# A change to a kernel

A Trainium2 kernel in raw Bass. Each change is traced through the code before it is run; then its result is given, and at the end why.

## The inputs

From the reference program:

~~~python
kernel_name = 'mk_decoder_preln_d4_seqx_r8_8dcc5b'
~~~

The reference program's inputs, by name, type and shape:

~~~text
x: float32 [4, 512, 128]
ctx_1024: float32 [4, 77, 128]
mask_BxS2_bk0: bool [4, 77]
L0_attn_W_attn: float32 [128, 384]
L0_attn_b_attn: float32 [384]
L0_attn_W_proj: float32 [128, 128]
L0_attn_b_proj: float32 [128]
L0_attn_temperature: float32 [1]
L0_xattn_Wk: float32 [128, 128]
L0_xattn_Wv: float32 [128, 128]
L0_xattn_bv: float32 [128]
L0_xattn_Wq: float32 [128, 128]
L0_xattn_bq: float32 [128]
L0_xattn_Wo: float32 [128, 128]
L0_xattn_bo: float32 [128]
L0_ffn_gate_w: float32 [16, 128]
L0_ffn_gate_bias: float32 [16]
L0_ffn_Wg: float32 [16, 64, 128]
L0_ffn_Wu: float32 [16, 64, 128]
L0_ffn_Wd: float32 [16, 128, 64]
L0_ffn_Ws_g: float32 [128, 128]
L0_ffn_Ws_u: float32 [128, 128]
L0_ffn_Ws_d: float32 [128, 128]
L1_attn_wq: float32 [128, 128]
L1_attn_wk: float32 [128, 128]
L1_attn_wv: float32 [128, 128]
L1_attn_wo: float32 [128, 128]
L1_attn_bo: float32 [128]
L1_xattn_w_sim: float32 [384]
L1_xattn_b_sim: float32 [1]
L1_xattn_W_qv: float32 [512, 128]
L1_xattn_b_qv: float32 [128]
L1_ffn_router_w: float32 [64, 128]
L1_ffn_e_bias: float32 [64]
L1_ffn_gate_w: float32 [64, 128, 64]
L1_ffn_up_w: float32 [64, 128, 64]
L1_ffn_down_w: float32 [64, 64, 128]
L1_ffn_sh_gate_w: float32 [128, 256]
L1_ffn_sh_up_w: float32 [128, 256]
L1_ffn_sh_down_w: float32 [256, 128]
L2_attn_W: float32 [128, 384]
L2_xattn_rms_scale: float32 [128]
L2_xattn_q_w: float32 [4, 128, 32]
L2_xattn_kv_w: float32 [2, 1, 128, 32]
L2_xattn_out_w: float32 [4, 32, 128]
L2_ffn_Wq: float32 [16, 128, 64]
L2_ffn_Wk: float32 [16, 128, 64]
L2_ffn_Wv: float32 [16, 8, 128, 64]
L2_ffn_Wo: float32 [16, 8, 64, 128]
L2_ffn_Wsel_v: float32 [16, 8, 128]
L2_ffn_Wsel_o: float32 [16, 8, 128]
L2_ffn_ln1_g: float32 [128]
L2_ffn_ln1_b: float32 [128]
L2_ffn_ln2_g: float32 [128]
L2_ffn_ln2_b: float32 [128]
L2_ffn_W1: float32 [128, 512]
L2_ffn_b1: float32 [512]
L2_ffn_W2: float32 [512, 128]
L2_ffn_b2: float32 [128]
L3_attn_Wq: float32 [128, 128]
L3_attn_Wk: float32 [128, 128]
L3_attn_Wv: float32 [128, 128]
L3_xattn_w_q: float32 [128, 1024]
L3_xattn_w_k: float32 [128, 1024]
L3_xattn_w_v: float32 [128, 1024]
L3_xattn_w_o: float32 [1024, 128]
L3_ffn_gate_w: bfloat16 [32, 128]
L3_ffn_bias: float32 [32]
L3_ffn_W1: bfloat16 [32, 128, 64]
L3_ffn_W3: bfloat16 [32, 128, 64]
L3_ffn_W2: bfloat16 [32, 64, 128]
L3_ffn_sw1: bfloat16 [64, 128]
L3_ffn_sw3: bfloat16 [64, 128]
L3_ffn_sw2: bfloat16 [128, 64]
~~~

## The kernel

This version passes the check below. Parts that the changes do not touch are left out, as marked.

~~~python
import math
from contextlib import ExitStack
import numpy as np
import concourse.bass as bass
from concourse import mybir
STAGES = tuple(range(10))
B, S, D = 4, 512, 128
P = 128
TPB = S // P
NT = B * TPB
N = B * S
L = 77
# ... lines 13 to 41 left out
        self.nc, self.T, self.dve, self.src = nc, T, dve, src
# ... lines 43 to 57 left out
def layernorm(nc, T, src, dst, dstT, loads=(), load_sem=None, more=(), more_sem=None, begun=(), times=None, aside=None, columns=None, eps=1e-5, zeros=()):
# ... lines 59 to 134 left out
    T.used = []
class Stage:
    def __init__(self, nc, T, name):
        self.nc, self.T, self.name, self.ctx, self.held, self.sems = nc, T, name, ExitStack(), ExitStack(), []
# ... lines 139 to 145 left out
    def sb(self, name, shape, dt=F32):
        return self.ctx.enter_context(self.nc.sbuf_tensor(f"{self.name}_{name}", shape, dt))
    def sem(self, name):
        self.sems.append(self.held.enter_context(self.nc.semaphore(f"{self.name}_{name}")))
        return self.sems[-1]
def l0_attention(nc, T, A):
# ... lines 152 to 159 left out
    STRIDE = HD + R * HD
    with Stage(nc, T, "l0a") as st:
# ... lines 162 to 172 left out
        ones = st.sb("ones", [P, G * STRIDE])
# ... lines 174 to 178 left out
        yT = st.sb("yT", [P, 2, S])
        loaded, prepared, ones_ready, x_biased = (st.sem(n) for n in ("loaded", "prepared", "ones_ready", "x_biased"))
        projected, taken, high, split_q, split_k, v_ready = (
            st.sem(n) for n in ("projected", "taken", "high", "split_q", "split_k", "v_ready"))
        scored, masked, expd, turned, copied_a, copied_v, pv_done, inverted, yT_ready, out_ready, added = (
            st.sem(n) for n in ("scored", "masked", "expd", "turned", "copied_a", "copied_v", "pv_done", "inverted", "yT_ready",
                                "out_ready", "added"))
        score_seen, off = st.sem("score_seen"), st.sem("off")
# ... lines 187 to 200 left out
        with nc.Block() as block:
            @block.vector
            def _(dve):
                link = chain(T, dve)
                def take_v(b):
                    dve.wait_ge(projected, PIECES * b + PIECES)
# ... lines 207 to 238 left out
                for k in range(QUADS + 4):
                    j = k - 3
                    if 0 <= j < QUADS and j % G == G - 1:
# ... lines 242 to 247 left out
                        nc.vector.tensor_tensor(yT[:, b % 2, tt * P:(tt + 1) * P], obank[:, 0:P], rinv[:, :], ALU.mult)\
                            .then_inc(yT_ready, 1)
# ... lines 250 to 271 left out
            def _(pool):
# ... lines 273 to 281 left out
                nc.gpsimd.memset(ones[:, :].rearrange("p (g c) -> p g c", c=STRIDE)[:, :, 0:HD], 1.0).then_inc(ones_ready, 1)
# ... lines 283 to 290 left out
            def _(act):
                def take(b, n):
                    g, kind = divmod(n, 2)
                    act.wait_ge(projected, PIECES * b + n + 1)
# ... lines 295 to 300 left out
                    if kind:
                        nc.scalar.activation(raw[:, n % 4, :], home(b, n)[:, :], ACT.Identity, bias=cols[:, G + g:G + g + 1])\
                            .then_inc(taken, 1)
                    else:
                        nc.scalar.activation(raw[:, n % 4, :], home(b, n)[:, :], ACT.Identity, bias=qbias[:, g:g + 1],
                                             scale=qscales[:, g:g + 1]).then_inc(taken, 1)
                def round_high(b, n):
                    g, kind = divmod(n, 2)
                    act.wait_ge(taken, 2 * G * b + n + 1)
# ... lines 310 to 346 left out
            def _(pe):
                def project(b, n):
                    if b >= 1:
                        if n:
                            pe.wait_ge(taken, 2 * G * b + n)
                        elif b == 1:
                            pe.wait_ge(taken, 2 * G)
                        else:
                            pe.wait_ge(added, b - 1)
                    elif n == 2 * G:
                        pe.wait_ge(taken, 1)
                    at = home(b, n)
                    if n < 2 * G:
                        g, kind = divmod(n, 2)
                        c = (kind * G + g) * P
                        out = nc.tensor.matmul(at[:, :], w[:, c:c + P], T.LNT[:, b * S:(b + 1) * S], start=True, stop=True)
                    else:
                        for t in range(TPB):
                            out = nc.tensor.matmul(at[:, t * D:(t + 1) * D], T.LNT[:, b * S + t * P:b * S + (t + 1) * P],
                                                   w[:, 2 * G * P:2 * G * P + D], start=True, stop=True)
                    out.then_inc(projected, 1)
                def score(k):
# ... lines 369 to 375 left out
                    else:
                        pe.wait_ge(taken, 2 * G)
# ... lines 378 to 383 left out
                def turn(j, r):
                    pe.wait_ge(expd, R * j + r + 1)
                    before = 2 * j + r // 2
                    if before:
                        pe.wait_ge(copied_v if r % 2 else copied_a, before)
                    for t in range(place(j)[1] + 1):
                        out = nc.tensor.transpose(tbank[r % 2][:, t * P:(t + 1) * P], pr[:, j % RING, r, t * P:(t + 1) * P],
                                                  T.ident[:, :])
                    out.then_inc(turned, 1)
                def weigh(j):
# ... lines 394 to 398 left out
                    if g == 0 and j // G >= 1:
                        pe.wait_ge(yT_ready, j // G)
# ... lines 401 to 415 left out
                for k in range(QUADS + 4):
# ... lines 417 to 426 left out
                    if k >= PER and k % PER == 3:
                        b = k // PER - 1
                        pe.wait_ge(yT_ready, TPB * b + TPB)
# ... lines 430 to 437 left out
def context_attention(nc, T, A, name, H, dk, HB, biased=False, rope=False, normed=False, keep_mask=False):
# ... lines 439 to 451 left out
    with Stage(nc, T, name) as st:
# ... lines 453 to 455 left out
        wo = st.sb("wo", [P, G, D])
        loaded = st.sem("loaded")
# ... lines 458 to 492 left out
        sems = ("prepared", "squared", "rooted", "cturned", "ct_ready", "projected", "taken_a", "taken_v", "scored", "dstep",
                "centred", "expd", "summed", "normal", "turned", "copied", "pv_done", "added", "rotated")
        prepared, squared, rooted, cturned, ct_ready, projected, taken_a, taken_v, scored, dstep, centred, expd, summed, normal, turned, \
            copied, pv_done, added, rotated = (st.sem(n) for n in sems)
# ... lines 497 to 501 left out
        with nc.Block() as block:
# ... lines 503 to 537 left out
            def _(pe):
                if normed:
                    pe.wait_ge(prepared, 1)
                    for b in range(B):
                        last = nc.tensor.transpose(T.bank[0][:, b * L:(b + 1) * L], cn[:, b, :], T.ident[0:L, 0:L])
# ... lines 543 to 547 left out
        with nc.Block() as block:
            @block.tensor
            def _(pe):
# ... lines 551 to 556 left out
                def project(b, n):
                    x = T.LNT[:, b * S:(b + 1) * S]
                    c = ctxT[:, b * L:(b + 1) * L]
                    at = b * NP + n
                    bank = pj[at % 2]
                    if at >= 2:
                        read_up_to(*divmod(at - 2, NP))
                    if n < R * G:
                        g, r = divmod(n, R)
                        last = nc.tensor.matmul(bank[:, :], wq[:, r, g, :], x, start=True, stop=True)
                    elif n < 2 * R * G:
                        g, r = divmod(n - R * G, R)
                        last = nc.tensor.matmul(bank[:, 0:L], wk[:, r, g, :], c, start=True, stop=True)
                    elif n < (2 * R + 1) * G:
                        last = nc.tensor.matmul(bank[:, 0:L], wv[:, n - 2 * R * G, :], c, start=True, stop=True)
                    else:
                        m = n - (2 * R + 1) * G
                        if m == 0:
                            read_up_to(b, n - 1)
                        r, g0 = divmod(m, G // VB)
                        for e in range(VB):
                            g = g0 * VB + e
                            last = nc.tensor.matmul(bank[0:L, e * D:(e + 1) * D], vT[r * dk:(r + 1) * dk, g, :],
                                                    wo[r * dk:(r + 1) * dk, g, :], start=True, stop=True)
                    last.then_inc(projected, 1)
                for b, n in START:
                    project(b, n)
                for i in range(NS + VLAG):
# ... lines 585 to 599 left out
                    if 0 <= j < NS:
# ... lines 601 to 603 left out
                        for e in range(HB):
                            last = nc.tensor.transpose(tbank[j % 2][0:L, e * P:(e + 1) * P], pr[:, j % RING, e, :],
                                                       T.ident[:, :])
# ... lines 607 to 620 left out
                    for b, n in pieces_at(i):
                        project(b, n)
# ... lines 623 to 637 left out
            def _(act):
# ... lines 639 to 642 left out
                def read(pieces):
                    for b, n in pieces:
                        if not by_dve[n]:
                            act.wait_ge(projected, b * NP + n + 1)
                            take(move, b, n).then_inc(taken_a, 1)
                read(START)
                for i in range(NS + TLAG):
                    if i < NS:
# ... lines 651 to 653 left out
                        nc.scalar.activation(pr[:, i % RING, :, :], sc[:, i % 2, :, :], ACT.Exp).then_inc(expd, 1)
# ... lines 655 to 669 left out
            def _(dve):
# ... lines 671 to 692 left out
                def read(pieces):
                    for b, n in pieces:
                        if by_dve[n]:
                            dve.wait_ge(projected, b * NP + n + 1)
# ... lines 697 to 748 left out
    def sb(self, name, shape):
        n = math.prod(shape[1:])
        at = [i for i, b in enumerate(self.buffers) if self.used[i] + n <= b.shape[1]][0]
        view = self.buffers[at][:, self.used[at]:self.used[at] + n]
        self.used[at] += n
        return view.rearrange("p (t e) -> p t e", e=shape[2]) if len(shape) == 3 else view
def expert_ffn(nc, T, A, name, E, K, route, NSH=1, half_weights=False, add_input=False, counted=False, followed=True):
    I = 64
    PAIRS = E // 2
    SLOTS = 4
# ... lines 759 to 762 left out
    with Stage(nc, T, name) as st:
# ... lines 764 to 782 left out
        w_whole = [st.sem(f"w_whole{i}") for i in range(SLOTS)] if half_weights else None
# ... lines 784 to 786 left out
        arrived = [st.sem(f"arrived{i}") for i in range(SLOTS)]
        w_high = [st.sem(f"w_high{i}") for i in range(SLOTS)]
        w_low = w_high if half_weights else [st.sem(f"w_low{i}") for i in range(SLOTS)]
        cw_here = [st.sem(f"cw_here{i}") for i in range(SLOTS)]
        cw_first = [st.sem(f"cw_first{c}") for c in range(B)]
        cw_stored = [st.sem(f"cw_stored{c}") for c in range(B)]
        loaded, widened, x_high, x_low, logits, scored, routed, cw_turned, cw_taken = (
            st.sem(n) for n in ("loaded", "widened", "x_high", "x_low", "logits", "scored", "routed", "cw_turned", "cw_taken"))
        up_done, gated, multiplied, hidden, hid_high, hid_low, down_done = (
            st.sem(n) for n in ("up_done", "gated", "multiplied", "hidden", "hid_high", "hid_low", "down_done"))
        taken, turned_back, closed = st.sem("taken"), st.sem("turned_back"), st.sem("closed")
        loads = [(router[:, :], A[f"{name}_router"]), (bias[:, :], A[f"{name}_bias"]),
                 (shared_raw[:, :, :], A[f"{name}_shared"])]
        if counted:
# ... lines 801 to 803 left out
            T.chosen, T.counts, T.count_bank = st.sem("chosen"), st.sem("counts"), T.bank[4]
            loads.append((tri[:, :], A["tri"]))
        T.router_bias = bias
# ... lines 807 to 829 left out
        with nc.Block() as block:
# ... lines 831 to 867 left out
            def _(pe):
# ... lines 869 to 913 left out
                def turn_back(c):
                    pe.wait_ge(taken, c + 1)
                    for t in range(TPB):
                        last = nc.tensor.transpose(acc[c][:, t * P:(t + 1) * P], outT[:, c * S + t * P:c * S + (t + 1) * P],
                                                   T.ident[:, :])
# ... lines 919 to 943 left out
                for c in range(B):
                    for t in range(TPB):
                        last = nc.tensor.transpose(turn_banks[c][0:E, t * P:(t + 1) * P], cw[:, c * TPB + t, :], T.ident[:, :])
# ... lines 947 to 961 left out
            def _(act):
# ... lines 963 to 980 left out
                def take(c):
                    act.wait_ge(closed, c + 1)
                    nc.scalar.activation(outT[:, c * S:(c + 1) * S], acc[c][:, :], ACT.Copy).then_inc(taken, 1)
# ... lines 984 to 1119 left out
def top_groups_then_experts(nc, T, rt, link, score, bias, NG, TG, K, fill):
    E = score.shape[2]
# ... lines 1122 to 1147 left out
        last = nc.vector.max(top[:, t, :], V[:, t, :])
# ... lines 1149 to 1153 left out
        last = nc.vector.match_replace(V[:, t, :], top[:, t, :], V[:, t, :], -3.0 * BIG)
    link(last)
    fill(part + 1)
def normalized(nc, rt, link, cw, scale, floor, clip, between=None):
    total = rt.sb("total", [P, NT])
    E = cw.shape[2]
# ... lines 1160 to 1188 left out
    expert_ffn(nc, T, A, "l1m", 64, 8, route, NSH=2)
def l3_moe(nc, T, A):
    E, CAP = 32, 2 * 512 * 4 // 32
    def route(nc, T, rt, dve, link, score, cw, shared_product):
        fill = fill_parts(shared_product, (0, 1))
        V = rt.sb("V", [P, NT, E])
        link(nc.vector.tensor_tensor(V, score[:, :, :], tiled(T.router_bias[:, :], NT), ALU.add))
        lower_top(nc, rt, link, V, 4, "expert", fill, 0)
        nc.vector.tensor_scalar(T.mask[:, :, :], V, -2.0 * BIG, None, ALU.is_lt).then_inc(T.chosen, 1)
        shared_product()
        chosen_scores(nc, link, V, score, cw)
        normalized(nc, rt, link, cw, 1.0, 1e-12, True, shared_product)
        shared_product()
        dve.wait_ge(T.counts, 1)
        counted = T.count_bank[:, :].rearrange("p (t e) -> p t e", e=E)
        link(nc.vector.scalar_tensor_tensor(cw[:, :, :], counted, float(CAP), cw[:, :, :], ALU.is_lt, ALU.mult))
    expert_ffn(nc, T, A, "l3m", 32, 4, route, half_weights=True, counted=True, followed=False)
def l1_attention(nc, T, A):
    H, HD = 16, 8
    KW = D + H
    with Stage(nc, T, "l1a") as st:
        wq = st.sb("wq", [P, D])
        wkv = st.sb("wkv", [P, 2 * D])
        wo = st.sb("wo", [P, D])
# ... lines 1213 to 1219 stand in the diff
        den = st.sb("den", [P, TPB, H])
# ... lines 1221 to 1229 stand in the diff
        k_psum = [T.bank[1 + i][:, :].rearrange("p (t c) -> p t c", t=2) for i in range(2)]
        o_psum = [T.bank[4 + i][:, 0:2 * KW].rearrange("p (t c) -> p t c", t=2) for i in range(2)]
# ... lines 1232 to 1303 stand in the diff
                    last.then_inc(mins, 1)
                def make_features(b):
# ... lines 1306 to 1316 stand in the diff
                    nc.vector.tensor_tensor(x, x, T.bank[7][:, :].rearrange("p (t c) -> p t c", t=TPB), ALU.add)\
                        .then_inc(added, 1)
                    dve.wait_ge(added, b + 1)
                    token_stats(nc, T, link, T.X[:, :, :], batch_tiles(b))
                nc.vector.memset(v[:, :, :, :], 1.0).then_inc(ones, 1)
                dve.wait_ge(loaded, 16 * len(loads))
                minima(0)
# ... lines 1324 to 1337 stand in the diff
                    last.then_inc(den_step, 1)
                    dve.wait_ge(den_step, b * 2 + 1)
                    nc.vector.reciprocal(den[:, :, :], den[:, :, :]).then_inc(den_step, 1)
                    dve.wait_ge(den_step, b * 2 + 2)
                    if b:
                        dve.wait_ge(y_turned, b)
                    for t in range(TPB):
                        last = nc.vector.tensor_tensor(y[:, t, :].rearrange("p (h d) -> p h d", h=H),
                                                       o_psum[t // 2][:, t % 2, 0:D].rearrange("p (h d) -> p h d", h=H),
                                                       spread(den[:, t, :], HD), ALU.mult)
# ... lines 1348 to 1355 stand in the diff
        cols = st.sb("cols", [P, 4])
        w = st.sb("w", [P, 4, D])
        bias = st.sb("bias", [P, D])
        c3 = st.sb("c3", [P, B * L])
        w2 = st.sb("w2", [P, P])
        drow = st.sb("drow", [P, B, L])
        sim = st.sb("sim", [P, 2, TPB, L])
        mx = st.sb("mx", [P, NT])
        rs = st.sb("rs", [P, NT])
        prT = st.sb("prT", [L, 2, S])
        hq = st.sb("hq", [P, 2, S])
        ehq = st.sb("ehq", [P, 2, S])
        row = st.sb("row", [1, 2, S])
        rowmax = st.sb("rowmax", [1, B])
        rowsum = st.sb("rowsum", [1, B])
        ecol = st.sb("ecol", [P, NT])
        w14 = st.sb("w14", [P, B, D])
        names = ("loaded", "prepared", "drow_done", "drow_ready", "sim_done", "centred", "expd", "normal", "turned",
                 "prT_ready", "hq_done", "hq_ready", "row_done", "rowmax_ready", "row_exp", "row_ready", "col_done",
                 "col_ready", "hc_done", "w_ready", "out_done", "added", "biased")
        loaded, prepared, drow_done, drow_ready, sim_done, centred, expd, normal, turned, prT_ready, hq_done, hq_ready, \
            row_done, rowmax_ready, row_exp, row_ready, col_done, col_ready, hc_done, w_ready, out_done, added, \
            biased = (st.sem(n) for n in names)
        loads = [(cols[:, :], A["l1c_cols"]), (w[:, :, :], A["l1c_w"]), (bias[:, :], A["l1c_bias"])]
        layernorm(nc, T, T.X[:, :, :], T.LNX[:, :, :], T.LNT[:, :], loads, loaded)
        with nc.Block() as block:
            @block.tensor
            def _(pe):
# ... lines 1384 to 1391 left out
                def attend(b):
# ... lines 1393 to 1395 left out
                    for t in range(TPB):
                        last = nc.tensor.transpose(T.bank[2][0:L, t * P:(t + 1) * P], sim[:, b % 2, t, :], T.ident[:, :])
# ... lines 1398 to 1400 left out
                    for t in range(TPB):
                        n = b * TPB + t
                        last = nc.tensor.matmul(T.bank[4][0:1, t * P:(t + 1) * P], mx[:, n:n + 1], T.ident[:, :],
# ... lines 1404 to 1409 left out
                def answer(b):
# ... lines 1411 to 1433 left out
                    last.then_inc(out_done, 1)
                def columns(b):
# ... lines 1436 to 1438 left out
                    for t in range(TPB):
                        last = nc.tensor.matmul(T.bank[5][:, t:t + 1], row[0:1, b % 2, t * P:(t + 1) * P],
                                                T.ident[0:1, 0:1], start=True, stop=True)
# ... lines 1442 to 1455 left out
            def _(act):
                def exponentials(b):
                    act.wait_ge(centred, b + 1)
                    nc.scalar.activation(sim[:, b % 2, :, :], sim[:, b % 2, :, :], ACT.Exp).then_inc(expd, 1)
                exponentials(0)
                for b in range(B):
# ... lines 1462 to 1464 left out
                    nc.scalar.activation(row[0:1, b % 2, :], T.bank[4][0:1, :], ACT.Exp, bias=rowmax[0:1, b:b + 1],
                                         accum_out=rowsum[0:1, b:b + 1]).then_inc(row_exp, 1)
                    if b + 1 < B:
                        exponentials(b + 1)
# ... lines 1469 to 1472 left out
            def _(dve):
# ... lines 1474 to 1498 left out
                def bring_rows(b):
# ... lines 1500 to 1509 left out
                    if b >= 2:
                        dve.wait_ge(out_done, b - 1)
# ... lines 1512 to 1518 left out
                def close(b):
                    dve.wait_ge(out_done, b + 1)
                    if b == 0:
                        dve.wait_ge(biased, 1)
                    x = T.X[:, b * TPB:(b + 1) * TPB, :]
                    nc.vector.tensor_tensor(x, x, T.bank[6][:, :].rearrange("p (t d) -> p t d", t=TPB), ALU.add)\
                        .then_inc(added, 1)
                    dve.wait_ge(added, b + 1)
                    token_stats(nc, T, link, T.X[:, :, :], batch_tiles(b))
                centre(0)
                normalize(0)
                for b in range(B + 1):
# ... lines 1531 to 1536 left out
                    if b:
                        close(b - 1)
# ... lines 1539 to 1542 left out
def l2_attention(nc, T, A, F):
    with Stage(nc, T, "l2a") as st:
# ... lines 1545 to 1549 left out
        names = ("loaded", "projected", "qk_ready", "scored", "max_ready", "expd", "v_scaled", "out_done",
                 "added", "v_step")
        loaded, projected, qk_ready, scored, max_ready, expd, v_scaled, out_done, added, v_step = (
            st.sem(n) for n in names)
# ... lines 1554 to 1556 left out
        with nc.Block() as block:
            @block.tensor
            def _(pe):
                def project(b):
                    x = T.LNT[:, b * S:(b + 1) * S]
                    if b:
                        pe.wait_ge(qk_ready, b)
                    for i in range(2):
                        nc.tensor.matmul(T.bank[i][:, :], w[:, i * D:(i + 1) * D], x, start=True, stop=True)
                    if b:
                        pe.wait_ge(v_scaled, b)
                    for t in range(TPB):
                        last = nc.tensor.matmul(T.bank[2][:, t * D:(t + 1) * D], x[:, t * P:(t + 1) * P], w[:, 2 * D:3 * D],
                                                start=True, stop=True)
                    last.then_inc(projected, 1)
# ... lines 1572 to 1579 left out
                project(0)
                scores(0)
                for b in range(B):
                    if b + 1 < B:
                        project(b + 1)
                        scores(b + 1)
                    if b == 0:
                        pe.wait_ge(F.normed, 1)
                        for c in range(B):
                            last = nc.tensor.transpose(T.bank[7][:, c * L:(c + 1) * L], F.cn[:, c, :], T.ident[0:L, 0:L])
# ... lines 1590 to 1599 left out
                    last.then_inc(out_done, 1)
            @block.scalar
            def _(act):
                def move(b):
                    act.wait_ge(projected, b + 1)
# ... lines 1605 to 1611 left out
                for b in range(B):
                    if b >= 2:
                        act.wait_ge(out_done, b - 1)
                    for t in range(TPB):
                        act.wait_ge(max_ready, b * TPB + t + 1)
                        nc.scalar.activation(e[:, b % 2, t, :], T.bank[3 + t][:, :], ACT.Exp, bias=nmx[:, b % 2, t:t + 1],
# ... lines 1618 to 1625 left out
            def _(dve):
                link = chain(T, dve)
                def add_output(b):
                    dve.wait_ge(out_done, b + 1)
# ... lines 1630 to 1640 left out
                for b in range(B):
# ... lines 1642 to 1650 left out
                    dve.wait_ge(projected, b + 1)
# ... lines 1652 to 1671 left out
def l2_attentions(nc, T, A):
    F = Shared()
    W = B * L
    with Stage(nc, T, "l2p") as st:
        F.wq, F.wk = st.sb("wq", [P, 2, P]), st.sb("wk", [P, 2, P])
        F.wv, F.wo = st.sb("wv", [P, P]), st.sb("wo", [P, D])
# ... lines 1678 to 1687 left out
        F.loaded, F.squared, F.eps_added, F.rooted, F.inverted, F.normed, F.turned, F.context_ready, F.scaled = (
            st.sem(n) for n in ("loaded", "squared", "eps_added", "rooted", "inverted", "normed", "turned", "context_ready", "scaled"))
        F.made, F.rotated, F.summed, F.taken = (st.sem(n) for n in ("made", "rotated", "summed", "taken"))
        F.loads = [(F.gain[:, :], A["l2x_gain"]), (F.wk[:, :, :], A["l2x_wk"]), (F.wv[:, :], A["l2x_wv"]),
                   (F.keep_bits[:, :, :], A["l2x_keep"]), (F.ktrig[:, :, :], A["l2x_ktrig"]), (F.wq[:, :, :], A["l2x_wq"]),
                   (F.wo[:, :], A["l2x_wo"]), (F.qtrig[:, :, :], A["l2x_qtrig"])]
        l2_attention(nc, T, A, F)
        l2_context(nc, T, A, F)
def l2_context(nc, T, A, F):
# ... lines 1697 to 1699 left out
    with Stage(nc, T, "l2x") as st:
# ... lines 1701 to 1705 left out
        names = ("projected", "read", "q_ready", "vo_made", "vo_taken", "scored", "filled", "maxed", "expd", "inverted", "normal", "turned",
                 "copied", "pv_done", "added")
        projected, read, q_ready, vo_made, vo_taken, scored, filled, maxed, expd, inverted, normal, turned, copied, pv_done, added = (
            st.sem(n) for n in names)
# ... lines 1710 to 1727 left out
        both = 1.0 + 1e-6
# ... lines 1729 to 1731 left out
        with nc.Block() as block:
            @block.tensor
            def _(pe):
                def project(b):
                    for i in range(2):
                        if b:
                            pe.wait_ge(read, 2 * (b - 1) + i + 1)
                        nc.tensor.matmul(pj[i][:, :], F.wq[:, i, :], T.LNT[:, b * S:(b + 1) * S], start=True, stop=True)\
                            .then_inc(projected, 1)
                project(0)
                for h in range(H):
                    rows = slice(h * HD, (h + 1) * HD)
                    for b in range(B):
                        last = nc.tensor.matmul(T.bank[2 + h][0:L, b * D:(b + 1) * D], F.vT[rows, b * L:(b + 1) * L], F.wo[rows, :],
                                                start=True, stop=True)
                    last.then_inc(vo_made, 1)
                project(1)
                for i in range(NT + VLAG):
# ... lines 1750 to 1757 left out
                    if i % TPB == 0 and TPB <= i < NT - TPB:
                        project(i // TPB + 1)
                    j = i - TLAG
                    if 0 <= j < NT:
# ... lines 1762 to 1766 left out
                        for h in range(H):
                            last = nc.tensor.transpose(tbank[j % 2][0:L, h * P:(h + 1) * P], pr[:, j % RING, h * L:(h + 1) * L],
                                                       T.ident[:, :])
# ... lines 1770 to 1782 left out
            def _(act):
# ... lines 1784 to 1787 left out
                for i in range(NT + TLAG):
                    if i < NT:
# ... lines 1790 to 1792 left out
                        for h in range(H):
                            cols = slice(h * L, (h + 1) * L)
                            out = nc.scalar.activation(pr[:, i % RING, cols], z[:, i % 2, cols], ACT.Exp, bias=nmx[:, i % RING, h:h + 1],
# ... lines 1796 to 1811 left out
            def _(dve):
                trailing = Trailing(nc, T, dve, T.X[:, :, :])
                def rotate(b):
                    for i in range(2):
                        dve.wait_ge(projected, 2 * b + i + 1)
# ... lines 1817 to 1864 left out
def l3_attention(nc, T, A, F):
    EPS = 1e-9
    with Stage(nc, T, "l3a") as st:
# ... lines 1868 to 1877 left out
        names = ("loaded", "projected", "taken", "scored", "first", "centred", "expd", "normal", "turned", "zT_ready",
                 "out_done", "added", "eps_ready")
        loaded, projected, taken, scored, first, centred, expd, normal, turned, zT_ready, out_done, added, eps_ready = (
            st.sem(n) for n in names)
        loads = [(w[:, :], A["l3a_w"]), (tril[:, :, :], A["tril"])]
        made, moved = st.sem("made"), st.sem("moved")
        folded = folding(F)
        layernorm(nc, T, T.X[:, :, :], T.LNX[:, :, :], T.LNT[:, :], loads, loaded, more=F.loads, more_sem=F.loaded)
        with nc.Block() as block:
            @block.tensor
            def _(pe):
                def fold(n):
# ... lines 1890 to 1898 left out
                    elif kind == "keys_in" or kind == "values_out":
                        rows = slice(c * 64, (c + 1) * 64)
                        w_, m_ = (F.wqT, F.k) if kind == "keys_in" else (F.wo, F.v)
                        pe.wait_ge(moved, F.ready[n] + 1)
                        out = nc.tensor.matmul(bank[:, 0:B * L], w_[rows, a, :], m_[rows, a, :], start=True, stop=True)
                    else:
                        pe.wait_ge(moved, F.ready[n] + 1)
                        for e in range(c, min(c + 4, CHUNKS)):
                            wide = min(P, F.HL - e * P)
                            out = nc.tensor.transpose(bank[0:wide, (e - c) * P:(e - c + 1) * P],
                                                      F.vt[:, a, e * P:e * P + wide], T.ident[:, :])
# ... lines 1910 to 1914 left out
                for b in range(B):
                    for i in range(3):
                        n = 3 * b + i
                        if n >= 6:
                            pe.wait_ge(taken, n - 5)
# ... lines 1920 to 1927 left out
                        last.then_inc(projected, 1)
                        if n >= 4:
                            fold_some(n - 4)
                pe.wait_ge(taken, 3 * B)
# ... lines 1932 to 1941 left out
                for t in range(TPB):
# ... lines 1943 to 1949 left out
                    for b in range(B):
# ... lines 1951 to 1953 left out
                        for j in range(t + 1):
                            last = nc.tensor.transpose(T.bank[4 + n % 2][:, j * P:(j + 1) * P], z[:, b, j * P:(j + 1) * P],
                                                       T.ident[:, :])
# ... lines 1957 to 1963 left out
                    last.then_inc(out_done, 1)
            @block.scalar
            def _(act):
                def keep(n):
# ... lines 1968 to 1975 left out
                    elif kind == "keys_in" or kind == "values_out":
                        whole = F.kp if kind == "keys_in" else F.vt
# ... lines 1978 to 1987 left out
                for n in range(3 * B):
                    b, i = divmod(n, 3)
                    act.wait_ge(projected, n + 1)
# ... lines 1991 to 1998 left out
                    out.then_inc(taken, 1)
                    if n >= 4:
                        keep_some(n - 4)
                for t in range(TPB):
# ... lines 2003 to 2008 left out
                    nc.scalar.activation(z[:, :, 0:W], z[:, :, 0:W], ACT.Exp).then_inc(expd, 1)
# ... lines 2010 to 2016 left out
            def _(dve):
                link = chain(T, dve)
                def add_output(t):
                    dve.wait_ge(out_done, t + 1)
# ... lines 2021 to 2052 left out
def l3_context(nc, T, A, F):
# ... lines 2054 to 2057 left out
    with Stage(nc, T, "l3x") as st:
# ... lines 2059 to 2063 left out
        scored, centred, expd, summed, normal, turned, copied, pv_done, added = (st.sem(n) for n in names)
# ... lines 2065 to 2070 left out
        with nc.Block() as block:
            @block.tensor
            def _(pe):
                for i in range(NT + VLAG):
                    if i < NT:
                        for e, (h, n) in enumerate(GROUPS):
                            if i:
                                pe.wait_ge(centred, 3 * (i - 1) + e + 1)
                            nc.tensor.matmul(sbank[e][:, 0:n * L], T.LNT[:, i * P:(i + 1) * P],
                                             F.kp[:, i // TPB, h * L:(h + n) * L], start=True, stop=True).then_inc(scored, 1)
# ... lines 2081 to 2103 left out
            def _(act):
                for i in range(NT + TLAG):
                    if i < NT:
                        act.wait_ge(centred, 3 * i + 3)
                        nc.scalar.activation(pr[:, i % RING, :], pr[:, i % RING, :], ACT.Exp).then_inc(expd, 1)
# ... lines 2109 to 2166 left out
def l3_attentions(nc, T, A):
    F = Shared()
    F.HL = 16 * L
    with Stage(nc, T, "l3p") as st:
        F.wqT, F.wk, F.wv, F.wo = (st.sb(n, [P, 8, P]) for n in ("wqT", "wk", "wv", "wo"))
        F.loaded = st.sem("loaded")
        F.loads = [(t[:, :, :], A["l3x_" + n]) for t, n in ((F.wk, "wk"), (F.wqT, "wqT"), (F.wv, "wv"), (F.wo, "wo"))]
        F.k, F.v = st.sb("k", [P, 8, B * L]), st.sb("v", [P, 8, B * L])
        F.kp, F.vt = st.sb("kp", [P, B, F.HL]), st.sb("vt", [P, B, F.HL])
# ... lines 2176 to 2178 left out
def l2_moe_attention(nc, T, A):
    H, HD, E = 16, 64, 8
    PAIRS, SLOTS = H // 2, 2
# ... lines 2182 to 2194 left out
    with Stage(nc, T, "l2m") as st:
# ... lines 2196 to 2200 left out
        loaded = st.sem("loaded")
        loads = [(ln1[:, :, :], A["l2m_ln1"]), (ln2[:, :, :], A["l2m_ln2"]), (b1[:, :], A["l2m_b1"]), (b2[:, :], A["l2m_b2"]),
                 (trig[:, :, :], A["l2m_trig"]), (cols[:, :], A["l2m_cols"])]
        with Stage(nc, T, "l2h") as sh:
# ... lines 2205 to 2213 left out
            wo = [sh.sb(f"wo{i}", [P, E, D]) for i in range(SLOTS)]
# ... lines 2215 to 2233 left out
            fresh_in, wo_in0, wo_in1, logits, squashed, pick_step, x_high, x_low, w_high, w_low, \
                qk_high, qk_low, gates_ready, made, read, roped, v_step, v_ready, scored, maxed, expd, \
                turned, copied, pv_done, inverted, scaled, factored, gated, y_done, added, go_turned, go_copied, \
                go_stored, gt_in0, gt_in1, src_turned, src_copied = (sh.sem(n) for n in names)
# ... lines 2238 to 2269 left out
            with nc.Block() as block:
# ... lines 2271 to 2321 left out
                def _(pe):
# ... lines 2323 to 2367 left out
                    def project(it, g, e):
                        s, b, _ = place(g * TPB)
                        if e == 0 and b == 0:
                            pe.wait_ge(wo_in[s], it * 16 + g // GROUPS * 16 + 16)
                        if e == 0 and g >= 1:
                            pe.wait_ge(added, it * GROUPS + g)
                        pe.wait_ge(gated, it * GROUPS * E + g * E + e + 1)
                        nc.tensor.matmul(ybank[:, :], wo[s][:, e, :], og[:, e % 4, :], start=(e == 0), stop=(e == E - 1))\
                            .then_inc(y_done, 1)
# ... lines 2377 to 2713 left out
        with Stage(nc, T, "l2f") as sf:
# ... lines 2715 to 2720 left out
            w_loaded, up_done, hidden, down_done, added, row_made, gained, residual, offset, \
                spread_known, rooted, shifted, even, odd, times_gain, summed = (sf.sem(n) for n in names)
            layernorm(nc, T, T.LNX[:, :, :], T.LNX[:, :, :], T.LNT[:, :], [(w1[:, :], A["l2m_w1"]), (w2[:, :, :], A["l2m_w2"])],
                      w_loaded, columns=cols)
            with nc.Block() as block:
# ... lines 2726 to 2747 left out
                def _(act):
                    for n in range(4 * B):
# ... lines 2750 to 2753 left out
                        nc.scalar.activation(hid[:, c % 2, f, :], T.bank[f][:, :], ACT.Relu, bias=b1[:, f:f + 1]).then_inc(hidden, 1)
# ... lines 2755 to 2828 left out
    T = Shared()
    T.dve_steps = T.ln_calls = 0
    T.used, T.ln_known = [], []
    with ExitStack() as ctx:
        def sb(name, shape, dt=F32):
            return ctx.enter_context(nc.sbuf_tensor(name, shape, dt))
        T.X = sb("X", [P, NT, D])
        T.LNX = sb("LNX", [P, NT, D])
        T.LNT = sb("LNT", [P, N])
        T.CTX = sb("CTX", [L, B, D])
        T.CTXT = sb("CTXT", [P, B * L])
        T.ident = sb("ident", [P, P])
        T.zeros = sb("zeros", [P, P])
        T.rev = sb("rev", [P, 64])
        T.rooted = sb("rooted", [P, 1])
        T.ln_stats = sb("ln_stats", [P, NT, 6])
        T.ln_mv = sb("ln_mv", [P, NT, 2])
        T.ln_var_eps, T.ln_rstd, T.ln_shift = (sb(n, [P, NT]) for n in ("ln_var_eps", "ln_rstd", "ln_shift"))
        T.twin = ctx.enter_context(nc.psum_tensor("twin", [P, 2, 512], F32))
        single = [ctx.enter_context(nc.psum_tensor(f"bank{i}", [P, 512], F32)) for i in range(6)]
        T.bank = single[0:2] + [T.twin[:, 0, :], T.twin[:, 1, :]] + single[2:6]
        T.dve_step, T.ln_var, T.ln_std, T.ln_scaled, T.ln_even, T.ln_odd, T.ln_turned, inputs, stored = (
            ctx.enter_context(nc.semaphore(n))
            for n in ("dve_step", "ln_var", "ln_std", "ln_scaled", "ln_even", "ln_odd", "ln_turned", "inputs", "stored"))
# ... lines 2853 to 3006 left out
~~~

## The check

Each version is built for the chip and then run in the instruction-level simulator with its race detector on. The run must end, and the outputs must be finite and agree with the reference within bounds. A version can fail by a data race, a semaphore race, a deadlock, NaN or inf, wrong values, a read of memory that it has not written, or a refusal by the build. The simulator fills memory that was never written with NaN and refuses most reads of bytes that still belong to an earlier tile.

## Change 1, to the kernel above

~~~diff
--- before.py
+++ after.py
@@ -1213,7 +1213,8 @@
         bo = st.sb("bo", [P, D])
         same = st.sb("same", [P, KW])
         qm, qe = (st.sb(n, [P, S]) for n in ("qm", "qe"))
-        km, ke = (st.sb(n, [P, TPB, D]) for n in ("km", "ke"))
+        km, ke, kp = (st.sb(n, [P, TPB, D]) for n in ("km", "ke", "kp"))
+        qp = st.sb("qp", [P, S])
         qf, kf = st.sb("qf", [P, 2, S]), st.sb("kf", [P, 2, TPB, D])
         v = st.sb("v", [P, 2, TPB, D + 1])
         kv = st.sb("kv", [P, KW])
@@ -1221,9 +1222,9 @@
         y = st.sb("y", [P, TPB, D])
         yT = st.sb("yT", [P, S])
         names = ("loaded", "projected", "mins", "exps", "features", "kv_done", "kv_ready", "out_done",
-                 "den_step", "y_ready", "y_turned", "yT_ready", "proj_done", "added", "ones")
+                 "den_step", "y_ready", "y_turned", "yT_ready", "proj_done", "added", "ones", "taken")
         loaded, projected, mins, exps, features, kv_done, kv_ready, out_done, den_step, y_ready, y_turned, \
-            yT_ready, proj_done, added, ones = (st.sem(n) for n in names)
+            yT_ready, proj_done, added, ones, taken = (st.sem(n) for n in names)
         loads = [(wq[:, :], A["l1a_wq"]), (wkv[:, :], A["l1a_wkv"]), (wo[:, :], A["l1a_wo"]), (bo[:, :], A["l1a_bo"]),
                  (same[:, :], A["l1a_same"])]
         layernorm(nc, T, T.X[:, :, :], T.LNX[:, :, :], T.LNT[:, :], loads, loaded)
@@ -1232,72 +1233,88 @@
         with nc.Block() as block:
             @block.scalar
             def _(act):
-                def exponentials(b):
-                    act.wait_ge(mins, b + 1)
+                def positives_and_exponentials(b):
+                    act.wait_ge(projected, b + 1)
+                    if b:
+                        act.wait_ge(features, b)
                     if b >= 2:
                         act.wait_ge(kv_done, b - 1)
+                    nc.scalar.activation(qp[:, :], T.bank[0][:, :], ACT.Relu)
+                    for i in range(2):
+                        nc.scalar.activation(kp[:, 2 * i:2 * i + 2, :], k_psum[i][:, :, 0:D], ACT.Relu)
+                        last = nc.scalar.activation(v[:, b % 2, 2 * i:2 * i + 2, 0:D], k_psum[i][:, :, D:2 * D], ACT.Copy)
+                    last.then_inc(taken, 1)
+                    act.wait_ge(mins, b + 1)
                     nc.scalar.activation(qe[:, :], qm[:, :], ACT.Exp)
-                    nc.scalar.activation(ke[:, :, :], km[:, :, :], ACT.Exp)
-                    for i in range(2):
-                        last = nc.scalar.activation(v[:, b % 2, 2 * i:2 * i + 2, 0:D], k_psum[i][:, :, D:2 * D], ACT.Copy)
-                    last.then_inc(exps, 1)
+                    nc.scalar.activation(ke[:, :, :], km[:, :, :], ACT.Exp).then_inc(exps, 1)
+                def turned_copy(b):
+                    act.wait_ge(y_turned, b + 1)
+                    nc.scalar.activation(yT[:, :], T.bank[6][:, :], ACT.Copy).then_inc(yT_ready, 1)
                 act.wait_ge(ones, 1)
-                exponentials(0)
-                for b in range(B + 1):
+                for b in range(B):
+                    positives_and_exponentials(b)
                     if b:
-                        act.wait_ge(y_turned, b)
-                        nc.scalar.activation(yT[:, :], T.bank[6][:, :], ACT.Copy).then_inc(yT_ready, 1)
-                    if b + 1 < B:
-                        exponentials(b + 1)
+                        turned_copy(b - 1)
                 roots_next(nc, T)
+                turned_copy(B - 1)
             @block.tensor
             def _(pe):
                 def project(b):
                     if b:
-                        pe.wait_ge(features, b)
+                        pe.wait_ge(taken, b)
+                        pe.wait_ge(mins, b)
                     x = T.LNT[:, b * S:(b + 1) * S]
                     nc.tensor.matmul(T.bank[0][:, :], wq[:, :], x, start=True, stop=True)
                     for t in range(TPB):
                         last = nc.tensor.matmul(k_psum[t // 2][:, t % 2, :], x[:, t * P:(t + 1) * P], wkv[:, :],
                                                 start=True, stop=True)
                     last.then_inc(projected, 1)
+                def turn(b):
+                    pe.wait_ge(y_ready, b + 1)
+                    if b:
+                        pe.wait_ge(yT_ready, b)
+                    for t in range(TPB):
+                        last = nc.tensor.transpose(T.bank[6][:, t * P:(t + 1) * P], y[:, t, :], T.ident[:, :])
+                    last.then_inc(y_turned, 1)
+                def project_out(b):
+                    pe.wait_ge(yT_ready, b + 1)
+                    if b:
+                        pe.wait_ge(added, b)
+                    for t in range(TPB):
+                        last = nc.tensor.matmul(T.bank[7][:, t * D:(t + 1) * D], yT[:, t * P:(t + 1) * P], wo[:, :],
+                                                start=True, stop=True)
+                    last.then_inc(proj_done, 1)
                 pe.wait_ge(loaded, 16 * len(loads))
                 project(0)
-                for b in range(B + 1):
-                    if b < B:
-                        pe.wait_ge(features, b + 1)
-                        for t in range(TPB):
-                            last = nc.tensor.matmul(T.bank[3][:, 0:D + 1], kf[:, b % 2, t, :], v[:, b % 2, t, :], start=(t == 0),
-                                                    stop=(t == TPB - 1))
-                        last.then_inc(kv_done, 1)
-                    if b + 1 < B:
-                        project(b + 1)
+                project(1)
+                for b in range(B):
                     if b:
-                        pe.wait_ge(y_ready, b)
-                        if b >= 2:
-                            pe.wait_ge(yT_ready, b - 1)
-                        for t in range(TPB):
-                            last = nc.tensor.transpose(T.bank[6][:, t * P:(t + 1) * P], y[:, t, :], T.ident[:, :])
-                        last.then_inc(y_turned, 1)
-                    if b < B:
-                        pe.wait_ge(kv_ready, b + 1)
-                        for t in range(TPB):
-                            last = nc.tensor.matmul(o_psum[t // 2][:, t % 2, :], qf[:, b % 2, t * P:(t + 1) * P], kv[:, :],
-                                                    start=True, stop=True)
-                        last.then_inc(out_done, 1)
+                        turn(b - 1)
+                    pe.wait_ge(features, b + 1)
                     if b:
-                        pe.wait_ge(yT_ready, b)
-                        if b >= 2:
-                            pe.wait_ge(added, b - 1)
-                        for t in range(TPB):
-                            last = nc.tensor.matmul(T.bank[7][:, t * D:(t + 1) * D], yT[:, t * P:(t + 1) * P], wo[:, :],
-                                                    start=True, stop=True)
-                        last.then_inc(proj_done, 1)
+                        pe.wait_ge(kv_ready, b)
+                    for t in range(TPB):
+                        last = nc.tensor.matmul(T.bank[3][:, 0:D + 1], kf[:, b % 2, t, :], v[:, b % 2, t, :], start=(t == 0),
+                                                stop=(t == TPB - 1))
+                    last.then_inc(kv_done, 1)
+                    if b:
+                        project_out(b - 1)
+                    pe.wait_ge(kv_ready, b + 1)
+                    for t in range(TPB):
+                        last = nc.tensor.matmul(o_psum[t // 2][:, t % 2, :], qf[:, b % 2, t * P:(t + 1) * P], kv[:, :],
+                                                start=True, stop=True)
+                    last.then_inc(out_done, 1)
+                    if b + 2 < B:
+                        project(b + 2)
+                turn(B - 1)
+                project_out(B - 1)
             @block.vector
             def _(dve):
                 link = chain(T, dve)
                 def minima(b):
                     dve.wait_ge(projected, b + 1)
+                    if b:
+                        dve.wait_ge(exps, b)
                     nc.vector.tensor_scalar(qm[:, :], T.bank[0][:, :], 0.0, None, ALU.min)
                     for i in range(2):
                         last = nc.vector.tensor_scalar(km[:, 2 * i:2 * i + 2, :], k_psum[i][:, :, 0:D], 0.0, None, ALU.min)
@@ -1306,11 +1323,8 @@
                     dve.wait_ge(exps, b + 1)
                     if b >= 2:
                         dve.wait_ge(out_done, b - 1)
-                    nc.vector.scalar_tensor_tensor(qf[:, b % 2, :], T.bank[0][:, :], 0.0, qe[:, :], ALU.max, ALU.add)
-                    for i in range(2):
-                        last = nc.vector.scalar_tensor_tensor(kf[:, b % 2, 2 * i:2 * i + 2, :], k_psum[i][:, :, 0:D], 0.0,
-                                                              ke[:, 2 * i:2 * i + 2, :], ALU.max, ALU.add)
-                    last.then_inc(features, 1)
+                    nc.vector.tensor_tensor(qf[:, b % 2, :], qp[:, :], qe[:, :], ALU.add)
+                    nc.vector.tensor_tensor(kf[:, b % 2, :, :], kp[:, :, :], ke[:, :, :], ALU.add).then_inc(features, 1)
                 def close(b):
                     dve.wait_ge(proj_done, b + 1)
                     x = T.X[:, b * TPB:(b + 1) * TPB, :]
@@ -1324,14 +1338,16 @@
                 link(nc.vector.tensor_tensor(T.X[:, :, :], T.X[:, :, :], tiled(bo[:, :], NT), ALU.add))
                 make_features(0)
                 for b in range(B):
+                    if b + 1 < B:
+                        minima(b + 1)
                     dve.wait_ge(kv_done, b + 1)
                     if b:
                         dve.wait_ge(out_done, b)
                     nc.vector.tensor_tensor(kv[:, 0:D], T.bank[3][:, 0:D], same[:, 0:D], ALU.mult)
                     nc.vector.tensor_scalar(kv[:, D:KW], same[:, D:KW], T.bank[3][:, D:D + 1], None, ALU.mult)\
                         .then_inc(kv_ready, 1)
-                    if b + 1 < B:
-                        minima(b + 1)
+                    if b:
+                        close(b - 1)
                     dve.wait_ge(out_done, b + 1)
                     for i in range(2):
                         last = nc.vector.tensor_scalar(den[:, 2 * i:2 * i + 2, :], o_psum[i][:, :, D:KW], 1e-6, None, ALU.add)
@@ -1348,8 +1364,6 @@
                     last.then_inc(y_ready, 1)
                     if b + 1 < B:
                         make_features(b + 1)
-                    if b:
-                        close(b - 1)
                 close(B - 1)
 def l1_coattention(nc, T, A):
     with Stage(nc, T, "l1c") as st:
~~~

### Trace

1. Hunk by hunk.
- Buffers: adds `kp` [P, TPB, D] and `qp` [P, S] in SBUF, 2 KiB per partition each.
- Semaphores: adds `taken`.
- ACT: `positives_and_exponentials(b)` reads banks 0, 1 and 2 into `qp`, `kp` and `v`, increments `taken`, waits on `mins`, then writes `qe` and `ke` and increments `exps`. `turned_copy` is split out, and `roots_next` moves before the last `turned_copy`.
- PE: `project(b)` waits on `taken` and `mins` in place of `features`. `turn` and `project_out` become functions, and the loop is reordered so that `project` runs two batches ahead.
- DVE: `minima(b)` gains a wait on `exps`. `make_features` reads only SBUF. `minima(b+1)` and `close(b-1)` move earlier.

2. Space and operands. Growth is 4 KiB per partition in a small stage. `ACT.Relu` from PSUM to fp32 SBUF is legal for ScalarE, and `tensor_tensor` with two SBUF inputs is legal for VectorE. All operands start at partition 0, so no quadrants differ. The shapes agree: `kp` slices are [P, 2, D] against `k_psum[i][:, :, 0:D]`, and `qp` is [P, 512] against bank 0.

3. Can the loops deadlock? By hand with B = 4:
- PE runs `project(0)`, giving projected=1. ACT (ones=1) sets taken=1; DVE `minima(0)` sets mins=1. ACT sets exps=1 and DVE features=1.
- `project(1)` needs taken 1 and mins 1, and gives projected=2. PE at b=0 needs features 1 and sets kv_done=1.
- DVE at b=0 runs `minima(1)` (projected 2, exps 1), giving mins=2, then kv_done 1 to kv_ready=1. PE sets out_done=1, and `project(2)` needs taken 2 and mins 2.
- ACT at b=1 needs projected 2 and features 1, and sets taken=2 and exps=2. It then waits for y_turned 1 in `turned_copy(0)`. DVE sets y_ready=1 and features=2.
- PE at b=1: `turn(0)` gives y_turned=1, ACT gives yT_ready=1, then kv_done=2, then `project_out(0)` gives proj_done=1. DVE `close(0)` needs only that, after kv_ready=2.
- Middle trip: ACT at b=2 needs projected 3, features 2 and kv_done 1, all reached.
- Last trip: ACT at b=3 needs features 3 and kv_done 2, then `turned_copy(2)`. After the loop, `turn(3)` needs y_ready 4 and yT_ready 3.

The printed waits therefore have no cycle.

4. `roots_next(nc, T)` now precedes `turned_copy(B - 1)`. If it waited for the statistics of the last `close`, it would hang, since `close(3)` needs proj_done 4, which needs that copy. Its body is left out. `T.rooted` of shape [P, 1] would fit a one-column warm-up of a table, but that cannot be confirmed, so the verdict does not rest on it.

5. Reuse of the SBUF buffers.
- `qp`, `kp`, `qe` and `ke` at b are rewritten after `act.wait_ge(features, b)`, and `features` rides on the last reader.
- `qm` and `km` are rewritten after `dve.wait_ge(exps, b)`, which rides on the `ke` exponential behind the `qe` one in ACT's strict FIFO.
- `v[:, b % 2]` is rewritten after `kv_done` b-1. For b=2 that is kv_done 1, the reader of slot 0.
- `kf[:, b % 2]` for b=2 follows DVE's own wait for kv_done 1, and `qf` follows out_done 1.
- `yT` at b waits for y_turned b+1. `turn(b)` follows `project_out(b-1)` in PE order, and matmuls complete in order.

These close.

6. Reuse of PSUM by TensorE.
- Banks 0 to 2: `project(b)` waits on `taken` b (ACT's last read) and `mins` b (DVE's last read), so both readers are covered.
- Bank 3 waits on `kv_ready` b.
- The `o_psum` write at b waits on kv_ready b+1, which DVE issues after reading o_psum at b-1.
- Bank 6 waits on `yT_ready` b, bank 7 on `added` b.

No write meets a reader.

7. Can two readers meet in one bank? ACT: `act.wait_ge(projected, b + 1)`, then `nc.scalar.activation(qp[:, :], T.bank[0][:, :], ACT.Relu)`, then bank 1 twice and bank 2 twice. DVE: `dve.wait_ge(projected, b + 1)`, then `tensor_scalar(qm[:, :], T.bank[0][:, :], ...)`, then banks 1 and 2.

For b=0 both are released by the same projected=1. ACT's other wait is `ones`, which DVE set before its wait on `loaded`. The ACT wait on `mins` now comes after the five PSUM reads, and DVE's new wait on `exps` applies only for b ≥ 1 and concerns batch b-1. So nothing orders the Relu of bank 0 against the min of bank 0, on all 128 partitions and in the same window. Banks 1 and 2 follow likewise.

8. Was this ordered before? Yes: the removed code had `act.wait_ge(mins, b + 1)` ahead of ACT's only PSUM reads, and DVE's later reads of banks 0 to 2 came after `dve.wait_ge(exps, b + 1)`, where `exps` rode on ACT's `v` copy. The three phases alternated, and the change removes that alternation.

9. Does a read against a read count? The Trainium skill's page "PSUM — Partial Sum Buffer" says that two different engines on one bank and 32-partition quadrant at the same time raise `PSUM_COLLISION`, a ScalarE read with a VectorE read included, and that colliding readers mostly get wrong data. Separate destinations do not help, since the bank itself is shared.

10. Later trips. For b=1, ACT waits for projected 2 and features 1, and DVE reaches `minima(1)` right after issuing features 1, also waiting for projected 2. The streams start together again. For b=2 and b=3, `projected` or `features` again releases both sides, with nothing between them.

11. Weighing. Waits, slots and write-after-read pairs close. The fault is the unordered pair of ACT and DVE reads of banks 0, 1 and 2, first met at batch 0 on bank 0. It is a bank conflict by the chip's rules. The remaining doubt is whether the race detector counts two reads, with a smaller doubt over the hidden `roots_next`. The forecast is a data race of the bank-conflict kind.

Verdict before the run: it fails with a data race (chance of passing: 42 in 100).

### Result

The version failed with a data race.

~~~text
PsumBankConflict: PSUM bank conflict (core 0): Activation READ(bank0) and the earlier DVE READ(bank0) both use PSUM bank 2, partitions 0-31, and nothing orders them: the earlier instruction is DVE instruction #1095 and engine Activation is only synchronized with DVE instructions through #1094.
Prior Instruction I-8422 : DVE TensorScalarPtr wait:S[l1a_projected]>=1 out=[dt.float32@l1a_qm_set:[[512, 128], [1, 512]]] in=[dt.float32@bank0_set:[[512, 128], [1, 512]], 0] op0=AluOpType.min reverse0=False op1=AluOpType.bypass reverse1=False apply_transpose=False is_tensor_scalar_addr=False is_scalar_tensor_tensor=False is_tensor_tensor_scan=False negate_second_output=False 
Current Instruction I-8250 : ACT Activation wait:S[l1a_projected]>=1 out=[dt.float32@l1a_qp_set:[[512, 128], [1, 512]]] in=[dt.float32@bank0_set:[[512, 128], [1, 512]], 0, 1, 0] func=ActivationFunctionType.Relu 
~~~

## Trying a fix

Step 7 found it: I-8422 is DVE's `qm` min, #1095, and I-8250 is ACT's `qp` Relu. Both wait only for `l1a_projected` >= 1 and read bank0, PSUM bank 2. ACT needs `mins` before its reads; banks 1 and 2 are covered likewise.

~~~diff
--- before.py
+++ after.py
@@ -1236,4 +1236,5 @@
                 def positives_and_exponentials(b):
                     act.wait_ge(projected, b + 1)
+                    act.wait_ge(mins, b + 1)
                     if b:
                         act.wait_ge(features, b)
@@ -1245,5 +1246,4 @@
                         last = nc.scalar.activation(v[:, b % 2, 2 * i:2 * i + 2, 0:D], k_psum[i][:, :, D:2 * D], ACT.Copy)
                     last.then_inc(taken, 1)
-                    act.wait_ge(mins, b + 1)
                     nc.scalar.activation(qe[:, :], qm[:, :], ACT.Exp)
                     nc.scalar.activation(ke[:, :, :], km[:, :, :], ACT.Exp).then_inc(exps, 1)
~~~

ACT reads banks 0 to 2 only after DVE's last minimum of that batch. DVE returns to them after the next `projected`, which PE gives only after `taken`. No cycle arises: `minima(b)` needs `projected` b+1 and `exps` b, neither of which depends on ACT's reads of batch b. Counts and space stay unchanged. The remaining risk is a second fault hidden by the first, chiefly in left-out code such as `roots_next`. Chance of passing: 90 in 100.

The patched version passed the check.

The run confirms that the patched version passes the check; it was not run on a chip. The patch cures the fault for banks 0, 1 and 2. It gives up the overlap of ACT's reads with DVE's minima of the same batch and keeps the rest of the change. The retained `act.wait_ge(projected, b + 1)` is now implied by `mins`. By the code, a wait in `minima(b)` for `taken` b+1 is another place to mend.

## Why change 1 failed

The rule comes from the message and from the Trainium skill's page "PSUM — Partial Sum Buffer": two engines may not use one bank and quadrant at once, reads against reads included.

Before the change, `mins` stood ahead of the scalar reads of banks 1 and 2, bank 0 had no scalar read, and `exps` stood ahead of the later vector reads.

A chip would be harmed where the reads overlap: that page measured the error and mostly wrong data. This kernel on a chip: not run.

The trace in hindsight. The forecast of the trace was right. Step 7 decided it, and step 9 supplied the rule.

Step 8 is false in "ACT's only PSUM reads": the removed code also had `nc.scalar.activation(yT[:, :], T.bank[6][:, :], ACT.Copy)`. The true claim covers banks 1 and 2, the only ones of banks 0 to 2 that the scalar engine then read.

Step 10's "with nothing between them" holds only in the sense that nothing orders the two sides: before batches 2 and 3 the scalar engine also runs `turned_copy(0)` and `turned_copy(1)`, which wait for `y_turned` 1 and 2. The reads of banks 0 to 2 stay unordered all the same.

Two doubts of step 11 close: the checker counts two reads, and `roots_next`, left open in step 4 on left-out lines, does not fail the check, since the patched version keeps its place. The orders of steps 5 and 6 also stand in that version; the order of step 3 changes only in that `mins` now comes before `taken`.

To carry over. When a change adds or moves a ScalarE read of a PSUM bank that VectorE also reads in the same 32-partition quadrant, check that semaphore waits order the two reads, even if neither writes the bank and both properly wait for the matmul.
